# Compressed step schedule for the last node pairs in both dense node pipelines of the two-layer GNN kernel

A Trainium2 kernel in raw Bass, reviewed for correctness before it was run.

## The reference

~~~python
import numpy as np
import jax
import jax.numpy as jnp
def _softmax(x, axis=-1):
    return jax.nn.softmax(x, axis=axis)
def _gelu(x):
    return jax.nn.gelu(x, approximate=True)
def _silu(x):
    return jax.nn.silu(x)
def _sigmoid(x):
    return jax.nn.sigmoid(x)
def _layernorm(x, axis=-1, eps=1e-05):
    m = jnp.mean(x, axis=axis, keepdims=True)
    v = jnp.var(x, axis=axis, keepdims=True)
    return (x - m) / jnp.sqrt(v + eps)
def _scatter_add(tgt, idx, src, axis=0):
    return tgt.at[idx].add(src)
def _segment_sum(src, seg, n):
    return jax.ops.segment_sum(src, seg, n)
kernel_name = 'mk_gnn_resnorm_d2_gnn_r8_fe4812'
def setup_inputs(seed: int=0):
    np.random.seed(seed)
    _w = jnp.asarray
    def _rec_inputs():
        import jax
        import jax.numpy as jnp
        _gk = jax.random.key(seed)
        x = -0.0002117 + 1 * jax.random.normal(jax.random.fold_in(_gk, 1), (12500, 256), jnp.float32)
        src = jax.random.randint(jax.random.fold_in(_gk, 2), (200000,), 0, 12500, jnp.int32)
        dst = jax.random.randint(jax.random.fold_in(_gk, 3), (200000,), 0, 12500, jnp.int32)
        _o = jnp.argsort(dst, stable=True)
        src = src[_o]
        dst = dst[_o]
        edge_weight = jax.random.uniform(jax.random.fold_in(_gk, 13), (200000,), jnp.float32, 0.0, 1)
        return (x, src, dst, edge_weight)
    x, src, dst, edge_weight = _rec_inputs()
    def _L0_gnn_setup():
        import jax, jax.numpy as jnp
        import numpy as np
        N = 12500
        E = 200000
        DIN = 256
        DOUT = 128
        H = 4
        DH = DOUT // H
        ORDER = 1
        EPS = 1e-09
        NEG_SLOPE = 0.2
        def _leaky(x):
            return jnp.where(x >= 0, x, NEG_SLOPE * x)
        key = jax.random.key(seed)
        ks = jax.random.split(key, 8)
        feat_in = jax.random.normal(ks[0], (N, DIN), jnp.float32)
        row = jax.random.randint(ks[1], (E,), 0, N)
        col = jax.random.randint(ks[2], (E,), 0, N)
        adj_vals = jax.random.uniform(ks[3], (E,), jnp.float32)
        W = jax.random.normal(ks[4], (ORDER + 1, H, DIN, DH), jnp.float32) * 0.05
        b = jnp.zeros((ORDER + 1, H, DH), jnp.float32)
        att = jax.random.normal(ks[5], (ORDER, H, 2 * DH), jnp.float32) * 0.05
        scale = jnp.ones((ORDER + 1, H, DH), jnp.float32)
        offset = jnp.zeros((ORDER + 1, H, DH), jnp.float32)
        return {'feat_in': feat_in, 'row': row, 'col': col, 'adj_vals': adj_vals, 'W': W, 'b': b, 'att': att, 'scale': scale, 'offset': offset}
    _L0_gnn_all = _L0_gnn_setup()
    _L0_gnn_in = {k: v for k, v in _L0_gnn_all.items() if k in ('W', 'b', 'att', 'scale', 'offset')}
    del _L0_gnn_all
    def _L1_gnn_setup():
        import jax, jax.numpy as jnp
        import numpy as np
        N_NODES = 1250
        N_EDGES = 40000
        IN_DIM = 256
        OUT_DIM = 256
        LN_EPS = 1e-05
        key = jax.random.key(seed)
        ks = jax.random.split(key, 4)
        x = jax.random.normal(ks[0], (N_NODES, IN_DIM), dtype=jnp.float32)
        edge_index = jax.random.randint(ks[1], (2, N_EDGES), 0, N_NODES, dtype=jnp.int64)
        W_msg = jax.random.normal(ks[2], (2 * IN_DIM, OUT_DIM), dtype=jnp.float32) / np.sqrt(2 * IN_DIM)
        b_msg = jnp.zeros((OUT_DIM,), dtype=jnp.float32)
        W_upd = jax.random.normal(ks[3], (IN_DIM + OUT_DIM, OUT_DIM), dtype=jnp.float32) / np.sqrt(IN_DIM + OUT_DIM)
        b_upd = jnp.zeros((OUT_DIM,), dtype=jnp.float32)
        gamma = jnp.ones((OUT_DIM,), dtype=jnp.float32)
        beta = jnp.zeros((OUT_DIM,), dtype=jnp.float32)
        return {'x': x, 'edge_index': edge_index, 'W_msg': W_msg, 'b_msg': b_msg, 'W_upd': W_upd, 'b_upd': b_upd, 'gamma': gamma, 'beta': beta}
    _L1_gnn_all = _L1_gnn_setup()
    _L1_gnn_in = {k: v for k, v in _L1_gnn_all.items() if k in ('W_msg', 'b_msg', 'W_upd', 'b_upd', 'gamma', 'beta')}
    del _L1_gnn_all
    return {'x': x, 'src': src, 'dst': dst, 'edge_weight': edge_weight, 'L0_gnn_W': _L0_gnn_in['W'], 'L0_gnn_b': _L0_gnn_in['b'], 'L0_gnn_att': _L0_gnn_in['att'], 'L0_gnn_scale': _L0_gnn_in['scale'], 'L0_gnn_offset': _L0_gnn_in['offset'], 'L1_gnn_W_msg': _L1_gnn_in['W_msg'], 'L1_gnn_b_msg': _L1_gnn_in['b_msg'], 'L1_gnn_W_upd': _L1_gnn_in['W_upd'], 'L1_gnn_b_upd': _L1_gnn_in['b_upd'], 'L1_gnn_gamma': _L1_gnn_in['gamma'], 'L1_gnn_beta': _L1_gnn_in['beta']}
def reference(x, src, dst, edge_weight, L0_gnn_W, L0_gnn_b, L0_gnn_att, L0_gnn_scale, L0_gnn_offset, L1_gnn_W_msg, L1_gnn_b_msg, L1_gnn_W_upd, L1_gnn_b_upd, L1_gnn_gamma, L1_gnn_beta):
    import jax
    import jax.numpy as jnp
    def _L0_gnn_ref(feat_in, row, col, adj_vals, W, b, att, scale, offset):
        import jax, jax.numpy as jnp
        import numpy as np
        N = 12500
        E = 200000
        DIN = 256
        DOUT = 128
        H = 4
        DH = DOUT // H
        ORDER = 1
        EPS = 1e-09
        NEG_SLOPE = 0.2
        def _leaky(x):
            return jnp.where(x >= 0, x, NEG_SLOPE * x)
        feat = jax.nn.relu(jnp.einsum('nd,ohdk->ohnk', feat_in, W) + b[:, :, None, :])
        feat_self = feat[0]
        feat_nei = feat[1]
        a_self, a_neigh = (att[0, :, :DH], att[0, :, DH:])
        att_s = _leaky(jnp.einsum('hnk,hk->hn', feat_self, a_self))
        att_n = _leaky(jnp.einsum('hnk,hk->hn', feat_nei, a_neigh))
        edge_w = (att_s[:, row] + att_n[:, col]) * adj_vals
        msgs = edge_w[..., None] * feat_nei[:, col, :]
        agg = jax.vmap(lambda m: jax.ops.segment_sum(m, row, num_segments=N))(msgs)
        feat = jnp.stack([feat_self, agg], axis=0)
        mean = feat.mean(axis=-1, keepdims=True)
        var = feat.var(axis=-1, keepdims=True) + EPS
        feat = (feat - mean) * scale[:, :, None, :] * jax.lax.rsqrt(var) + offset[:, :, None, :]
        per_order = feat.transpose(0, 2, 1, 3).reshape(ORDER + 1, N, H * DH)
        feat_out = jnp.concatenate([per_order[o] for o in range(ORDER + 1)], axis=1)
        return feat_out
    def _L1_gnn_ref(x, edge_index, W_msg, b_msg, W_upd, b_upd, gamma, beta):
        import jax, jax.numpy as jnp
        import numpy as np
        N_NODES = 1250
        N_EDGES = 40000
        IN_DIM = 256
        OUT_DIM = 256
        LN_EPS = 1e-05
        row, col = (edge_index[0], edge_index[1])
        msg_in = jnp.concatenate([x[row], x[col]], axis=-1)
        messages = jax.nn.relu(msg_in @ W_msg + b_msg)
        aggregated = jax.ops.segment_sum(messages, col, num_segments=x.shape[0])
        h = jax.nn.relu(jnp.concatenate([x, aggregated], axis=-1) @ W_upd + b_upd)
        mu = jnp.mean(h, axis=-1, keepdims=True)
        var = jnp.mean(jnp.square(h - mu), axis=-1, keepdims=True)
        return (h - mu) * jax.lax.rsqrt(var + LN_EPS) * gamma + beta
    edge_index = jnp.stack([src, dst])
    x = _layernorm(x + _L0_gnn_ref(x, src, dst, edge_weight, L0_gnn_W, L0_gnn_b, L0_gnn_att, L0_gnn_scale, L0_gnn_offset), axis=-1)
    x = _layernorm(x + _L1_gnn_ref(x, edge_index, L1_gnn_W_msg, L1_gnn_b_msg, L1_gnn_W_upd, L1_gnn_b_upd, L1_gnn_gamma, L1_gnn_beta), axis=-1)
    return x
_drawn_inputs = setup_inputs
def setup_inputs(seed=0):
    import zlib
    import numpy as np
    out = dict(_drawn_inputs(seed))
    spreads = {'L0_gnn_b': (0.0, 0.1),
     'L0_gnn_scale': (1.0, 0.2),
     'L0_gnn_offset': (0.0, 0.1),
     'L1_gnn_b_msg': (0.0, 0.1),
     'L1_gnn_b_upd': (0.0, 0.511),
     'L1_gnn_gamma': (1.0, 0.2),
     'L1_gnn_beta': (0.0, 0.1)}
    factors = {}
    for name, (base, spread) in spreads.items():
        noise = np.random.default_rng([zlib.crc32(name.encode()), seed]).standard_normal(out[name].shape)
        drawn = base * np.exp(spread * noise) if base else spread * noise
        out[name] = jnp.asarray(drawn.astype(out[name].dtype))
    for name, factor in factors.items():
        out[name] = (out[name] * factor).astype(out[name].dtype)
    return out
~~~

## The kernel before

This version passed the check below.

Parts that the change does not touch are left out, as marked.

~~~python
import concourse.bass as bass
from concourse import mybir
from contextlib import ExitStack
f32 = mybir.dt.float32
i32 = mybir.dt.int32
bf16 = mybir.dt.bfloat16
ALU = mybir.AluOpType
ACT = mybir.ActivationFunctionType
AX = mybir.AxisListType
N = 12500
E = 200000
NT = 98
NP = 49
LASTR = N - 97 * 128
NROW = NT * 128
CH = 1563
CROWS = 1664
NS = 1664
NGT = NS // 4
NG = 407
NC = 13
NB = 100
LANES = 125
COLS = 16
CAP = 48
PW = 5 * CAP + 2
LROWS = 19
LC = LROWS * 128
ZROW = NT * LROWS
C_ID, C_IO, C_LT, C_PID, C_STEP, C_DUMP = 0, 128, 256, 384, 385, 398
CW = 399
AW = 12032
A_M = 3
A_ROW = A_M + 2
A_BIAS = A_ROW + 3 + 2 + 15 + 1
A_CNT = A_BIAS + 4
A_FLAG = A_CNT + 2
A_TILE = A_FLAG + 8 + 14 + 2 + 4 + 1
A_CHUNK = A_TILE + 4
A_LOC = A_CHUNK + 10
S_PREP = 10 + 13 + 6
T_CNT = 7
T_TILE = T_CNT + 3 + 14 + 5
T_CHUNK = T_TILE + 3
T_DONE = T_CHUNK + 10
U_KEYS = {"u0": 4, "u1": 3}
U_EDGE = {"u0": 12, "u1": 12}
U_ROOT = 2 + 16
U_NORM = 7 + U_ROOT
U_X1 = 11 + U_ROOT + U_NORM
U_MID = U_X1 + 2
U_FIN = 5 + 2 * U_NORM
FIRSTS = [(2, c0, min(c0 + 4, NC)) for c0 in range(0, NC, 4)]
TABS = [(kind, c0, min(c0 + 4, NC)) for kind in range(2) for c0 in range(0, NC, 4)]
SHARED = {"b_" + n: ("s_" + m, NB) for n, m in (("hs", "oh"), ("me", "pr"), ("mm", "rk"), ("rc", "L"), ("rv", "F"), ("s2", "O"), ("sc", "lb"),
                                                ("sq", "ev"), ("var", "e2"), ("xc", "eq"), ("z", "or"), ("y", "pay"))}
SHARED.update({"d_xt" + g: ("a_xt" + g, 16 * (13 if g == "0" else 12)) for g in "012"})
SHARED.update({"f_" + n: ("d_" + m, NP) for n, m in (("oh", "ar"), ("m", "hs"), ("acc", "me"), ("ag", "xc"), ("qe", "rv"),
                                                     ("ot", "s2"), ("re", "sc"), ("sq", "z"))})
SHARED.update({"g_" + n: ("d_" + m, NP) for n, m in (("re", "re"), ("at", "lk"), ("tr", "u"), ("mm", "mm"), ("sq", "sq"), ("add", "x"),
                                                     ("r1", "rc"), ("v1", "var"), ("h", "as"))})
SHARED.update({"g_gm": ("a_gm", NP)})
# ... lines 63 to 66 left out
def wait(e, sem, v):
    if isinstance(v, int):
        if v > 0:
            e.wait_ge(sem, v)
    else:
        e.wait_ge(sem, v)
def drive(e, total, u, body, head=1, tail=0):
    for j in range(total):
        body(j, j % u, j // u)
def looped(e, total, body, tail=0):
    body(0, 0, 0)
    with e.Fori(1, total - tail) as i:
        body(i, 0, i)
    for j in range(total - tail, total):
        body(j, 0, j)
def owned(g):
    for j in (g // 8 - 1, g // 8):
        if 0 <= j < NP and g - 8 * j < 12:
            yield j, g - 8 * j
LAST_ROW = [33 * (p + 1) + 11 for p in range(NP)]
FIRST_B = [-(-n // 4) + 1 for n in LAST_ROW]
B_STEPS = 22
E_END = FIRST_B[NP - 1] + B_STEPS
FIRST_F = [-(-n // 4) + 3 for n in LAST_ROW]
F_STEPS = 18
F_END = FIRST_F[NP - 1] + F_STEPS
def dense(g, first, steps):
    for p in range(NP):
        if 0 <= g - first[p] < steps:
            yield p, g - first[p]
def sorting(e, body):
    for j in range(NB + 3):
        body(j, j % 4, j // 4, j < NP)
def uses(i, g, d, u):
    return i + ((g - d) // u + 1)
def gate(e, s):
    e.sem_inc(s, 1)
def uses2(i, g, d):
    return i * 2 + ((g - d) // 2 + 1)
def known(j, *conditions):
    return isinstance(j, int) and any(f(j) for f in conditions)
def gnn(nc, x, xT, src, dst, srcB, dstB, ewB, dst0, W0, b0, att, scale, offset, Wm, bm, Wu, bu, gam, bet, cst, out):
    ctx = ExitStack()
    with ctx:
        def sb(name, shape, dt=f32):
            return ctx.enter_context(nc.sbuf_tensor(name, shape, dt))
        sems = {}
        def S(name):
            name = SHARED[name][0] if name in SHARED else name
            if name not in sems:
                sems[name] = ctx.enter_context(nc.semaphore("q_" + name))
            return sems[name]
        def base(name):
            return SHARED[name][1] if name in SHARED else 0
        def waitn(e, name, v):
            if not isinstance(v, int) or v > 0:
                e.wait_ge(S(name), v + base(name))
        def dram(name, shape, dt=f32):
            return nc.dram_tensor(name, shape, dt).ap()
# ... lines 126 to 164 left out
        A = sb("arena", [128, AW])
# ... lines 166 to 169 left out
        def carve(buf, start=0):
            at = [start]
            def take(*shape):
                n = 1
                for s in shape:
                    n *= s
                v = buf[:, at[0]:at[0] + n]
                at[0] += n
                assert at[0] <= buf.shape[1], at[0]
                if len(shape) == 1:
                    return v
# ... lines 181 to 184 left out
        PS = [ctx.enter_context(nc.psum_tensor(f"ps{i}", [128, 512], f32)) for i in range(8)]
# ... lines 186 to 223 left out
        OHS = [b16(take((NT * COLS + 32) // 2)) for _ in range(4)]
        LB = [b16(take(NT // 2)) for _ in range(2)]
        PR = [grid(b16(take(NT * COLS // 2)), NT) for _ in range(2)]
        EQ = [grid(b16(take(120)), COLS - 1) for _ in range(2)]
        RK = grid(b16(take(COLS)), 2)
        OHR = grid(b16(take(CAP * COLS // 2)), CAP)
        PAY = [grid(b16(take(COLS * PW // 2)), PW) for _ in range(2)]
        EV = [take(5 * CAP + 1) for _ in range(2)]
        TK = [take(2 * CAP) for _ in range(2)]
        REC = [take(2 * CAP) for _ in range(4)]
# ... lines 234 to 241 left out
        diag = take(100)
        thr, first, rows, part, lower, flag, wide = (take(1) for _ in range(7))
        ri = take(1).bitcast(i32)
        st, fi, la, nf, bA, bB, dC = (take(100) for _ in range(7))
# ... lines 246 to 260 left out
        TS = [take(2, 256) for _ in range(4)]
        UN = take(2, 128)
# ... lines 263 to 272 left out
        OH = [take(4, 128) for _ in range(2)]
        GB = [take(4, 256) for _ in range(4)]
        XT0B = [take(2, 256) for _ in range(3)]
        X0 = [take(2, 256) for _ in range(2)]
        US = take(2, 128)
        SQ0 = take(2, 128)
        X1 = [take(2, 256) for _ in range(2)]
        XN = take(2, 256)
        XT1 = take(4, 128)
        PB = take(2, 256)
# ... lines 283 to 293 left out
        LBC = [take(512) for _ in range(3)]
        take = carve(tabE[:, :, :, :].rearrange("p a b c -> p (a b c)"))
        OT1 = [take(4, 128) for _ in range(2)]
        UH = [take(2, 256) for _ in range(3)]
        AT = take(4, 128)
        XR = wut[:, :, :]
        def turn(H, ring):
            return ring[H % len(ring)]
        QB = PS[0:3]
        AB = PS[3:7]
        PG = PS[7]
        WU = q4(wm[:, :, :].rearrange("p a b -> p (a b)"))
        WUB = WU[:, 2:4, :]
        GM, BB = attb[:, :], scb[:, :]
# ... lines 308 to 349 left out
        def finished(e):
            for g in range(3):
                e.wait_ge(S(f"g_st{g}"), 16 * (18 if g == 0 else 16))
        def unsorted(e, name, body):
            r = e.alloc_register(name)
# ... lines 355 to 358 left out
        def _(e):
# ... lines 360 to 394 left out
            def loadt(p, buf, j, g):
                waitn(e, p + "_mm", j - 3)
                if known(j, lambda j: j == NP - 1):
                    e.dma_start(buf[g % 4][:, :, 0:128 + LASTR],
                                xT.rearrange("(k p) n -> p k n", p=128)[:, :, j * 256:N]).then_inc(S(f"{p}_xt{g % 4}"), 16)
                else:
                    e.dma_start(buf[g % 4], xT.rearrange("(k p) n -> p k n", p=128)[:, :, bass.ds(j * 256, 256)])\
                     .then_inc(S(f"{p}_xt{g % 4}"), 16)
# ... lines 403 to 420 left out
            e.dma_start(d_tile.rearrange("c p -> p c"), tIe, allow_slow_non_contiguous=True).then_inc(s_tl, 16)
            e.wait_ge(s_tl, 48)
            e.dma_start(trowE[:, :], d_tile).then_inc(s_tl, 16)
            e.wait_ge(S("tb"), T_DONE)
            def columns(j):
                waitn(e, "d_mm", j - 2)
                n = 256 if j < NP - 1 else 128 + LASTR
                e.dma_start(XT0B[j % 3][:, :, 0:n], xT.rearrange("(k p) n -> p k n", p=128)[:, :, j * 256:j * 256 + n])\
                 .then_inc(S(f"d_xt{j % 3}"), 16)
            columns(0)
            columns(1)
            for g in range(E_END):
                for j, o in owned(g):
                    if o == 0 and j + 2 < NP:
                        columns(j + 2)
                    if o == 5:
                        waitn(e, f"d_st{j % 2}", 16 * (j // 2))
                        if j < NP - 1:
                            e.dma_start(X0[j % 2], pair(x, j)).then_inc(S(f"d_in{j % 2}"), 16)
                        else:
                            e.dma_start(X0[j % 2][:, 0, :], x[j * 256:j * 256 + 128, :]).then_inc(S(f"d_in{j % 2}"), 16)
                            e.dma_start(X0[j % 2][0:LASTR, 1, :], x[j * 256 + 128:N, :]).then_inc(S(f"d_in{j % 2}"), 16)
                    if o == 11:
                        waitn(e, "d_x", j + 1)
                        e.dma_start(pair(d_xp, j), X0[j % 2]).then_inc(S(f"d_st{j % 2}"), 16)
                for p, o in dense(g, FIRST_B, B_STEPS):
                    if o == 0:
                        waitn(e, f"d_st{p % 2}", 16 * (p // 2 + 1))
                        waitn(e, "b_s1", 16 * (p - 1))
                        e.dma_start(X1[p % 2], pair(d_xp, p)).then_inc(S(f"b_in{p % 2}"), 16)
                    if o == 14:
                        waitn(e, "b_xb", p + 1)
                        e.dma_start(pair(d_x1, p), X1[p % 2]).then_inc(S("b_s1"), 16)
                    if o == 17:
                        waitn(e, "b_pq", 3 * p + 1)
                        e.dma_start(pair(d_p, p), PB).then_inc(S("b_s3"), 16)
                    if o == 21:
                        waitn(e, "b_pq", 3 * p + 3)
                        e.dma_start(pair(d_u, p), PB).then_inc(S("b_s4"), 16)
            stored_b(e)
            waitn(e, "b_x", NP)
            e.dma_start(WUB, Wu[256:512, :].rearrange("(k p) n -> p k n", p=128)).then_inc(s_w, 16)
            e.dma_start(GM, gam.rearrange("(a n) -> a n", a=1).to_broadcast([128, 256])).then_inc(s_w, 16)
            e.wait_ge(S("lc"), 16)
            def spread(j):
                waitn(e, "f_ot", j - 2)
                e.dma_start(LBC[j % 3], d_loc[4 * j:4 * j + 4, :].rearrange("(o a) b -> o (a b)", o=1).to_broadcast([128, 512]))\
                 .then_inc(S(f"f_l{j % 3}"), 16)
            spread(0)
            spread(1)
            for g in range(F_END):
                if g + 2 < NG:
                    spread(g + 2)
                for p, o in dense(g, FIRST_F, F_STEPS):
                    if o == 0:
                        waitn(e, f"g_st{p % 3}", 16 * (p // 3))
                        e.dma_start(UH[p % 3], pair(d_u, p)).then_inc(S(f"g_in{p % 3}"), 16)
                    if o == 7:
                        waitn(e, "g_add", p)
                        e.dma_start(XR, pair(d_x1, p)).then_inc(S("g_x"), 16)
                    if o == 17:
                        waitn(e, "g_n2", 2 * (p + 1))
                        if p < NP - 1:
                            e.dma_start(pair(out, p), UH[p % 3]).then_inc(S(f"g_st{p % 3}"), 16)
                        else:
                            e.dma_start(out[p * 256:p * 256 + 128, :], UH[p % 3][:, 0, :]).then_inc(S(f"g_st{p % 3}"), 16)
                            e.dma_start(out[p * 256 + 128:N, :], UH[p % 3][0:LASTR, 1, :]).then_inc(S(f"g_st{p % 3}"), 16)
            finished(e)
        @block.gpsimd
        def _(e):
            e.memset(zer[:, :], 0.0).then_inc(s_pad, 1)
            e.memset(padi, -1).then_inc(s_pad, 1)
            e.memset(ones[:, :], 1.0).then_inc(s_pad, 1)
            e.wait_ge(s_A, A_ROW)
            e.indirect_dma_start(out=row_i[0:NT + 1, :], out_offset=None, in_=dst.rearrange("(p c) -> p c", p=125),
                                 in_offset=bass.IndirectOffsetOnAxis(ap=ri[0:NT + 1, :], axis=0)).then_inc(S("Ar"), 16)
            e.wait_ge(s_tab, 16 * 8)
            e.wait_ge(s_A, A_CHUNK)
            for k, (t, d) in enumerate(((dstF, gD.bitcast(i32)), (srcF, gS.bitcast(i32)))):
# ... lines 500 to 528 left out
            for g in range(4):
                e.wait_ge(S(f"a_ts{g}"), 16 * (13 if g == 0 else 12))
            e.wait_ge(S("tb"), T_CHUNK)
            for cc in range(NC):
# ... lines 533 to 553 left out
            def slow():
# ... lines 555 to 597 left out
                def final(j, g, i):
# ... lines 599 to 605 left out
                    if known(j, lambda j: j == NT - 1):
                        e.dma_start(out[(NT - 1) * 128:N, :], vN[0:LASTR, :]).then_inc(S("u_o"), 16)
                    else:
                        e.dma_start(out[bass.ds(j * 128, 128), :], vN).then_inc(S("u_o"), 16)
                looped(e, NT, final, tail=1)
# ... lines 611 to 613 left out
        def _(e):
            e.wait_ge(s_pad, 3)
            for n, (kind, c0, c1) in enumerate(TABS + FIRSTS):
# ... lines 617 to 620 left out
                elif kind == 1:
                    e.activation(tabS[:, c0 * 32:c1 * 32, :], v, ACT.Copy).then_inc(s_At, 1)
                else:
                    e.activation(tabK[:, c0 * 32:c1 * 32, :], v, ACT.Copy).then_inc(s_At, 1)
            def sort(j, g, i, a):
# ... lines 626 to 657 left out
            for n, (kind, c0, c1) in enumerate(TABS):
                e.wait_ge(S("tp"), n + 2)
                v = PS[n % 2][:, 0:(c1 - c0) * 128]
                if kind == 0:
                    e.activation(wi[:, c0 * 128:c1 * 128], v, ACT.Copy).then_inc(S("ta"), 1)
                else:
                    e.activation(tabE[:, c0 * 32:c1 * 32, 1, :], v.rearrange("p (a b) -> p a b", b=4), ACT.Copy).then_inc(S("ta"), 1)
            e.wait_ge(S("tb"), T_DONE)
# ... lines 666 to 697 left out
                    waitn(e, "b_tr", p)
                    waitn(e, "b_rn", p + 1)
                    for b in range(2):
                        e.activation(XN[:, b, :], X1[p % 2][:, b, :], ACT.Identity,
                                     bias=sb2(p, 104 + b, 1), scale=sb2(p, 102 + b, 1)).then_inc(S("b_nm"), 1)
                if o == 14:
                    waitn(e, "b_mm", 3 * p)
                    waitn(e, "b_tr", p + 1)
                    e.activation(XT1, q4(PS[3][:, :]), ACT.Copy).then_inc(S("b_xt"), 1)
                if o == 16:
                    waitn(e, "b_s4", 16 * p)
                    waitn(e, "b_mm", 3 * p + 1)
                    e.activation(PB, q2(PS[3][:, :]), ACT.Copy).then_inc(S("b_pq"), 1)
                if o == 18:
                    waitn(e, "b_mm", 3 * p + 2)
                    e.activation(big[:, 2 * p + 1:2 * p + 3, :], q2(PS[3][:, :]), ACT.Copy).then_inc(S("b_pq"), 1)
                if o == 20:
                    waitn(e, "b_s3", 16 * (p + 1))
                    waitn(e, "b_mm", 3 * p + 3)
                    e.activation(PB, q2(PS[3][:, :]), ACT.Copy).then_inc(S("b_pq"), 1)
            for g in range(E_END):
                if g <= NG:
                    edge0(g, g % 4, g // 4)
                for j, o in owned(g):
                    own(j, o)
                for p, o in dense(g, FIRST_B, B_STEPS):
                    node(p, o)
            stored_b(e)
            def onehot(j):
                waitn(e, "f_ag", 2 * (j - 3))
                for k in range(4):
                    s = e.activation(OH1[j % 4][:, k, :], iota, ACT.Square, bias=tabN[:, j, k:k + 1])
                s.then_inc(S("f_sq"), 1)
                waitn(e, "f_sq", j + 1)
                e.activation(OH1[j % 4], OH1[j % 4], ACT.Relu, scale=-1.0, bias=1.0).then_inc(S("f_oh"), 1)
            onehot(0)
            def node1(p, o):
                u = UH[p % 3]
                if o == 1:
                    waitn(e, "g_mm", p)
                    waitn(e, "g_tr", p + 1)
                    for b in range(2):
                        a = e.activation(AT[:, 2 * b:2 * b + 2, :], q4(PG[:, :])[:, 2 * b:2 * b + 2, :], ACT.Copy,
                                         scale=has[:, 2 * p + b:2 * p + b + 1])
                    a.then_inc(S("g_at"), 1)
                if o == 4:
                    waitn(e, "g_h", p + 1)
                    e.activation(u, u, ACT.Relu).then_inc(S("g_re"), 1)
                if o == 7:
                    waitn(e, "g_v1", p + 1)
                    e.activation(sm(p, 100, 2), sm(p, 98, 2), ACT.Sqrt).then_inc(S("g_sq"), 1)
                if o == 9:
                    waitn(e, "g_a1", 2 * (p + 1))
                    waitn(e, "g_rn", p + 1)
                    for b in range(2):
                        e.activation(u[:, b, :], u[:, b, :], ACT.Identity,
                                     bias=sm(p, 104 + b, 1), scale=sm(p, 102 + b, 1)).then_inc(S("g_n1"), 1)
                if o == 14:
                    waitn(e, "g_v2", p + 1)
                    e.activation(sm(p, 50, 2), sm(p, 48, 2), ACT.Sqrt).then_inc(S("g_sr"), 1)
                if o == 16:
                    waitn(e, "g_rm", p + 1)
                    for b in range(2):
                        e.activation(u[:, b, :], u[:, b, :], ACT.Identity,
                                     bias=sm(p, 54 + b, 1), scale=sm(p, 52 + b, 1)).then_inc(S("g_n2"), 1)
            for g in range(F_END):
                if g + 1 < NG:
                    onehot(g + 1)
                if g < NG:
                    waitn(e, "f_m", 2 * (g + 1))
                    e.activation(G1[g % 8], G1[g % 8], ACT.Relu).then_inc(S("f_re"), 1)
                for p, o in dense(g, FIRST_F, F_STEPS):
                    node1(p, o)
        @block.tensor
        def _(e):
            e.wait_ge(s_pad, 3)
            e.wait_ge(s_A, A_M)
            e.matmul(PS[6][0:NT + 1, 0:1], before[0:125, 0:NT + 1], ones[0:125, 0:1], start=True, stop=True).then_inc(s_Ap, 1)
            e.wait_ge(s_const, 16)
            e.wait_ge(s_A, A_CNT)
            e.matmul(PS[7][:, 0:NT + 1], ones[0:NT + 1, :], diag[0:NT + 1, 0:NT + 1], start=True, stop=True)
            e.matmul(PS[7][:, NT + 1:NT + 2], ones[0:125, :], flag[0:125, :], start=True, stop=True).then_inc(s_Ap, 1)
            for n, (kind, c0, c1) in enumerate(TABS + FIRSTS):
                if c0 == 0 and kind < 2:
                    e.wait_ge(s_A, (A_LOC, A_LOC + 1)[kind])
                wait(e, s_At, n - 1)
                for cc in range(c0, c1):
                    v = (gD, gS)[kind][:, cc, :] if kind < 2 else nf[:, cc:cc + 1].to_broadcast([128, 128])
                    m = e.transpose(PS[n % 2][:, (cc - c0) * 128:(cc - c0 + 1) * 128], v, ident)
                m.then_inc(s_Ap, 1)
            e.wait_ge(s_w, 16 * 13)
            e.wait_ge(s_A, A_BIAS)
            def bias(o, n):
                return e.matmul(o, onesb[0:3, :], b3[0:3, n, :], start=False, stop=True)
            def half(o, t, b, c0, n):
                for k in range(2):
                    e.matmul(o, t[:, k, b * 128:(b + 1) * 128], w0[:, k, c0:c0 + 128], start=(k == 0), stop=False)
# ... lines 795 to 856 left out
            def node(p, o):
# ... lines 858 to 865 left out
                if o in (15, 17, 19):
                    n = (o - 15) // 2
                    waitn(e, "b_xt", p + 1)
                    waitn(e, "b_pq", 3 * p + n)
                    for b in range(2):
                        v = PS[3][:, b * 256:b * 256 + 256]
                        for k in range(2):
                            w = wut[:, k, :] if n == 2 else wm[:, k, n * 256:n * 256 + 256]
                            m = e.matmul(v, XT1[:, 2 * b + k, :], w, start=(k == 0), stop=(n == k == 1))
                        if n != 1:
                            m = bias(v, 1 + n // 2)
                    m.then_inc(S("b_mm"), 1)
            def edge0(j, g, i):
                if not done(j, NG, 1):
                    q = (g - 1) % 2
                    waitn(e, "e_acc", 4 * (j - 2))
                    waitn(e, "e_oh", j)
                    waitn(e, "e_sw", j)
                    for k in range(4):
                        m = e.matmul(PS[4 + 2 * q + k // 2][:, (k % 2) * 256:(k % 2) * 256 + 256],
                                     OH[q][:, k, :], GB[(g - 1) % 4][:, k, :], start=True, stop=True)
                    m.then_inc(S("e_d"), 1)
            for g in range(E_END):
                if g <= NG:
                    edge0(g, g % 4, g // 4)
                for j, o in owned(g):
                    own(j, o)
                for p, o in dense(g, FIRST_B, B_STEPS):
                    node(p, o)
            waitn(e, "b_pq", 3 * NP)
            regs = [e.alloc_register(f"pet{k}") for k in range(4)]
            def edge1(j):
                if 2 <= j < NG + 2:
                    waitn(e, "f_re", j - 1)
                    waitn(e, "f_oh", j - 1)
                    for h in range(2):
                        H = 2 * (j - 2) + h
                        waitn(e, "f_acc", 2 * (H - 3))
                        for k in range(2):
                            m = e.matmul(turn(H, AB)[:, k * 256:k * 256 + 256], OH1[(j - 2) % 4][:, 2 * h + k, :],
                                         G1[(j - 2) % 8][:, 2 * h + k, :], start=True, stop=True)
                        m.then_inc(S("f_ag"), 1)
                if j < NG:
                    e.load(regs, four(trow, j))
                    ts = [e.snap(r, min_val=0, max_val=NT - 1) for r in regs]
                    waitn(e, "f_ot", j + 1)
                    for h in range(2):
                        H = 2 * j + h
                        waitn(e, "f_m", H - 2)
                        for k in range(2):
                            m = e.matmul(turn(H, QB)[:, k * 256:k * 256 + 256], OT1[j % 2][:, 2 * h + k, :],
                                         big[:, ts[2 * h + k] + 1, :], start=True, stop=True)
                        m.then_inc(S("f_qe"), 1)
            def node1(p, o):
                if o == 0:
                    waitn(e, "g_h", p)
                    waitn(e, "f_acc", min(LAST_ROW[p], 4 * NG))
                    for b in range(2):
                        for k in range(2):
                            m = e.transpose(PG[:, (2 * b + k) * 128:(2 * b + k + 1) * 128], big[:, 2 * p + b, k * 128:(k + 1) * 128], ident)
                    m.then_inc(S("g_tr"), 1)
                if o == 2:
                    waitn(e, "g_at", p + 1)
                    if p == 0:
                        e.wait_ge(s_w, 16 * 15)
                    for b in range(2):
                        for k in range(2):
                            m = e.matmul(PG[:, b * 256:(b + 1) * 256], AT[:, 2 * b + k, :], WUB[:, k, :], start=(k == 0), stop=(k == 1))
                    m.then_inc(S("g_mm"), 1)
            for g in range(F_END):
                edge1(g)
                for p, o in dense(g, FIRST_F, F_STEPS):
                    node1(p, o)
            def slow():
                def edges(name):
                    def one(j, g, i):
                        waitn(e, name + "v", j * U_EDGE[name] + 1)
                        e.transpose(PS[0][0:LANES, 0:LANES], ukf[0:LANES, :].to_broadcast([LANES, LANES]), ident[0:LANES, 0:LANES])\
                         .then_inc(S(name + "p"), 1)
                        waitn(e, name + "v", j * U_EDGE[name] + U_EDGE[name] - 1)
                        e.matmul(PS[1][0:LANES, 0:256], uE[0:LANES, 0:LANES], uM[0:LANES, :], start=True, stop=True)\
                         .then_inc(S(name + "p"), 1)
                    looped(e, 1600, one)
                edges("u0")
                e.wait_ge(S("u_l"), 96)
                def middle(j, g, i):
                    waitn(e, "umv", j * U_MID + U_X1)
                    for k in range(2):
                        m = e.transpose(PS[2][:, k * 128:(k + 1) * 128], vN[:, k * 128:(k + 1) * 128], ident)
                    m.then_inc(S("ump"), 1)
                    waitn(e, "umv", j * U_MID + U_MID - 1)
                    for k in range(2):
                        e.matmul(PS[3][:, :], vT[:, k * 128:(k + 1) * 128], wm[:, k, :], start=(k == 0), stop=False)
                    bias(PS[3][:, 0:256], 1).then_inc(S("ump"), 1)
                looped(e, NT, middle)
                edges("u1")
                waitn(e, "u_w", 32)
# ... lines 963 to 976 left out
        def _(e):
# ... lines 978 to 984 left out
            e.wait_ge(s_dl, 64)
            A1(e.tensor_copy(first[0:125, :], dst_i[0:125, 0:1]))
            A1(e.tensor_scalar(before[0:125, :], c[0:125, C_IO:C_IO + 100], 128.0, first[0:125, :], ALU.mult, ALU.is_gt))
            assert n[0] == A_M
            e.wait_ge(s_Ap, 1)
# ... lines 990 to 997 left out
            L = slice(0, LANES)
# ... lines 999 to 1153 left out
            B = slice(0, NT)
# ... lines 1155 to 1215 left out
            def own(j, o):
# ... lines 1217 to 1244 left out
                if o == 9:
                    waitn(e, f"d_in{j % 2}", 16 * (j // 2 + 1) + (16 if j == NP - 1 else 0))
                    e.tensor_tensor(X0[j % 2], X0[j % 2], bc2(ofb[:, :]), ALU.add).then_inc(S("d_of"), 1)
                    waitn(e, "d_z", j + 1)
# ... lines 1249 to 1293 left out
                    e.tensor_tensor(x1[:, :, 128:256], x1[:, :, 128:256], YB, ALU.add).then_inc(S("b_x"), 1)
                    waitn(e, "b_x", p + 1)
                    for b in range(2):
                        e.bn_stats(sb2(p, 80 + 6 * b, 6), x1[:, b, :]).then_inc(S("b_bn"), 1)
                mv = sb2(p, 92, 4).rearrange("p (b t) -> p b t", t=2)
                if o == 9:
                    waitn(e, "b_bn", 2 * (p + 1))
                    for b in range(2):
                        e.bn_aggr(sb2(p, 92 + 2 * b, 2), sb2(p, 80 + 6 * b, 6)).then_inc(S("b_ag"), 1)
                    waitn(e, "b_ag", 2 * (p + 1))
                    e.tensor_scalar(sb2(p, 98, 2), mv[:, :, 1], 1e-5, None, ALU.add).then_inc(S("b_v2"), 1)
                if o == 11:
                    waitn(e, "b_sr", p + 1)
                    e.reciprocal(sb2(p, 102, 2), sb2(p, 100, 2)).then_inc(S("b_r2"), 1)
                    waitn(e, "b_r2", p + 1)
                    e.scalar_tensor_tensor(sb2(p, 104, 2), mv[:, :, 0], -1.0, sb2(p, 102, 2), ALU.mult, ALU.mult).then_inc(S("b_rn"), 1)
                if o == 13:
                    waitn(e, "b_nm", 2 * (p + 1))
                    e.tensor_tensor(x1, XN, bc2(bbt[:, :]), ALU.add).then_inc(S("b_xb"), 1)
            e.wait_ge(S("w2"), 32)
            for g in range(E_END):
                if g <= NG + 1:
                    edge0(g, g % 4, g // 4)
                for j, o in owned(g):
                    own(j, o)
                for p, o in dense(g, FIRST_B, B_STEPS):
                    node(p, o)
            e.wait_ge(S("e_acc"), 4 * NG)
            waitn(e, "b_pq", 3 * NP)
            stored_b(e)
            def fits(j):
                waitn(e, f"f_l{j % 3}", 16 * (j // 3 + 1))
                waitn(e, "f_qe", 2 * (j - 1))
                e.tensor_scalar(OT1[j % 2].rearrange("p a b -> p (a b)"), LBC[j % 3], c[:, C_PID:C_PID + 1], None, ALU.is_equal)\
                 .then_inc(S("f_ot"), 1)
            fits(0)
            def tiles(j):
                if not 3 <= j < NG + 3:
                    return None
                e.load(regs, four(trow, j - 3))
                return [e.snap(r, min_val=0, max_val=NT - 1) for r in regs]
            def add(j, ts, k):
                if ts:
                    H = 2 * (j - 3) + k // 2
                    waitn(e, "f_ag", H + 1)
                    waitn(e, "f_acc", (j - 3) * 4 + k)
                    e.scalar_tensor_tensor(big[:, ts[k], :], big[:, ts[k], :], tabK[:, j - 3, k:k + 1],
                                           turn(H, AB)[:, (k % 2) * 256:(k % 2) * 256 + 256],
                                           ALU.mult, ALU.add).then_inc(S("f_acc"), 1)
            def message(j):
                if j < NG:
# ... lines 1345 to 1349 left out
            def node1(p, o):
# ... lines 1351 to 1355 left out
                if o in (5, 12):
                    waitn(e, "g_re" if o == 5 else "g_add", p + 1)
                    for b in range(2):
                        e.bn_stats(sm(p, 80 + 6 * b if o == 5 else 6 * b, 6), u[:, b, :]).then_inc(S("g_b1" if o == 5 else "g_b2"), 1)
                if o in (6, 13):
                    at, frm, to, n = (92, 80, 98, "1") if o == 6 else (12, 0, 48, "2")
                    waitn(e, "g_b" + n, 2 * (p + 1))
                    for b in range(2):
                        e.bn_aggr(sm(p, at + 2 * b, 2), sm(p, frm + 6 * b, 6)).then_inc(S("g_a" + n), 1)
                    waitn(e, "g_a" + n, 2 * (p + 1))
                    e.tensor_scalar(sm(p, to, 2), sm(p, at, 4).rearrange("p (b t) -> p b t", t=2)[:, :, 1], 1e-5, None,
                                    ALU.add).then_inc(S("g_v" + n), 1)
                if o in (8, 15):
                    at, sq, rc, rn, names = (92, 100, 102, 104, ("g_sq", "g_r1", "g_rn")) if o == 8 else (12, 50, 52, 54, ("g_sr", "g_r2", "g_rm"))
                    waitn(e, names[0], p + 1)
                    e.reciprocal(sm(p, rc, 2), sm(p, sq, 2)).then_inc(S(names[1]), 1)
                    waitn(e, names[1], p + 1)
                    e.scalar_tensor_tensor(sm(p, rn, 2), sm(p, at, 4).rearrange("p (b t) -> p b t", t=2)[:, :, 0], -1.0,
                                           sm(p, rc, 2), ALU.mult, ALU.mult).then_inc(S(names[2]), 1)
                if o == 10:
                    if p == 0:
                        e.wait_ge(s_w, 16 * 15)
                    waitn(e, "g_n1", 2 * (p + 1))
                    e.tensor_tensor(u, u, bc2(GM), ALU.mult).then_inc(S("g_gm"), 1)
                if o == 11:
                    e.wait_ge(S("g_x"), 16 * (p + 1))
                    waitn(e, "g_gm", p + 1)
                    e.tensor_tensor(u, u, XR, ALU.add).then_inc(S("g_add"), 1)
            for g in range(F_END):
                ts = tiles(g)
                add(g, ts, 0)
                if g + 1 < NG:
                    fits(g + 1)
                add(g, ts, 1)
                for p, o in dense(g, FIRST_F, F_STEPS):
                    if p % 2 == 0:
                        node1(p, o)
                add(g, ts, 2)
                for p, o in dense(g, FIRST_F, F_STEPS):
                    if p % 2 == 1:
                        node1(p, o)
                add(g, ts, 3)
                message(g)
            def slow():
                e.wait_ge(S("u_l"), 96)
                def counted(name, j, per):
                    at = [0]
                    def U(ins):
                        at[0] += 1
                        ins.then_inc(S(name), 1)
                        waitn(e, name, j * per + at[0])
                        go(e)
                    return U, at
                def rsqrt(U, v, y, t):
                    U(e.tensor_scalar(t.bitcast(i32), v.bitcast(i32), 1, None, ALU.arith_shift_right))
                    U(e.tensor_scalar(y.bitcast(i32), t.bitcast(i32), -1.0, 1597463007.0, ALU.mult, ALU.add))
                    for _ in range(4):
                        U(e.tensor_tensor(t, y, y, ALU.mult))
                        U(e.tensor_tensor(t, t, v, ALU.mult))
                        U(e.tensor_scalar(t, t, -0.5, 1.5, ALU.mult, ALU.add))
                        U(e.tensor_tensor(y, y, t, ALU.mult))
                def norm(U, buf, to, n, eps):
                    w = 256 // n
                    b = [128, n, w]
# ... lines 1420 to 1431 left out
                def edges(name, key, other):
                    def one(j, g, i):
                        U, at = counted(name + "v", j, U_EDGE[name])
                        waitn(e, name + "s", 16 * j)
                        go(e)
# ... lines 1437 to 1439 left out
                        if name == "u0":
                            U(e.tensor_copy(uwc[L], uW[L, bass.ds(j, 1)]))
                        assert at[0] == U_KEYS[name]
                        waitn(e, name + "p", 2 * j + 1)
                        go(e)
# ... lines 1445 to 1449 left out
                        U(e.tensor_tensor(uix[L], ufl[L], ukf[L], ALU.add))
                        waitn(e, name + "g", (16 if name == "u0" else 32) * (j + 1))
                        go(e)
                        if name == "u0":
                            U(e.tensor_scalar(uM[L], uG[L], uwc[L], None, ALU.mult))
                        else:
                            U(e.tensor_tensor(uM[L], uG[L], uQ[L], ALU.add))
                            U(e.tensor_scalar(uM[L], uM[L], 0.0, None, ALU.max))
                        waitn(e, name + "p", 2 * j + 2)
                        go(e)
                        U(e.tensor_copy(uO[L], PS[1][L, 0:256]))
                        assert at[0] == U_EDGE[name], at
                    looped(e, 1600, one)
                edges("u0", uS, uD)
                def middle(j, g, i):
                    U, at = counted("umv", j, U_MID)
                    waitn(e, "u_m", 32 * (j + 1))
                    go(e)
# ... lines 1468 to 1483 left out
                    norm(U, vX, vN, 1, 1e-5)
                    assert at[0] == U_X1, at
                    waitn(e, "ump", 2 * j + 1)
                    go(e)
# ... lines 1488 to 1490 left out
                    U(e.tensor_copy(vPQ, PS[3][:, :]))
                    assert at[0] == U_MID, at
                looped(e, NT, middle)
                edges("u1", uD, uS)
                def final(j, g, i):
                    U, at = counted("ufv", j, U_FIN)
                    waitn(e, "ufp", 2 * j + 1)
                    go(e)
# ... lines 1499 to 1506 left out
                    norm(U, vN, vN, 1, 1e-5)
                    assert at[0] == U_FIN, at
                waitn(e, "u_w", 32)
                looped(e, NT, final)
            unsorted(e, "dve_u", slow)
_INS = ['x', 'xT', 'src', 'dst', 'srcB', 'dstB', 'ewB', 'dst0', 'L0_gnn_W', 'L0_gnn_b', 'L0_gnn_att', 'L0_gnn_scale', 'L0_gnn_offset',
# ... lines 1513 to 1524 left out
def kernel(**inputs):
# ... lines 1526 to 1535 left out
    for name in _INS:
        a = _np.ascontiguousarray(laid[name] if name in laid else inputs[name])
        arrays[f"in_{name}_dram"] = a
        args.append(nc.dram_tensor(f"in_{name}_dram", a.shape, _mybir.dt.from_np(a.dtype), kind="ExternalInput").ap())
    a = constants()
    arrays["in_cst_dram"] = a
    args.append(nc.dram_tensor("in_cst_dram", a.shape, _mybir.dt.from_np(a.dtype), kind="ExternalInput").ap())
    args.append(nc.dram_tensor("out_0_dram", (N, 256), f32, kind="ExternalOutput").ap())
# ... lines 1544 to 1547 left out
~~~

## The change

Each pair of node tiles runs its dense steps interleaved with the edge groups, one step per group, so the last pairs still have many steps left when the edges run out. The change replaces the fixed `first[p] + o` placement by tables `AT_B` and `AT_F`. In these tables the late pairs take two or three steps per group, so only the final pair is left after the edges end. All engines read the same tables, and the waits inside each step are unchanged.

~~~diff
--- before.py
+++ after.py
@@ -89,12 +89,20 @@
 E_END = FIRST_B[NP - 1] + B_STEPS
 FIRST_F = [-(-n // 4) + 3 for n in LAST_ROW]
 F_STEPS = 18
 F_END = FIRST_F[NP - 1] + F_STEPS
-def dense(g, first, steps):
+def placed(first, steps, hurry):
+    at = {}
     for p in range(NP):
-        if 0 <= g - first[p] < steps:
-            yield p, g - first[p]
+        start, per = hurry.get(p, (steps, 1))
+        for o in range(steps):
+            g = first[p] + (o if o < start else start + (o - start) // per)
+            at.setdefault(g, []).append((p, o))
+    return at
+AT_B = placed(FIRST_B, B_STEPS, {NP - 5: (14, 2), NP - 4: (8, 2), NP - 3: (0, 2), NP - 2: (0, 3)})
+AT_F = placed(FIRST_F, F_STEPS, {NP - 3: (0, 2), NP - 2: (0, 3)})
+def dense(g, at):
+    return at.get(g, ())
 def sorting(e, body):
     for j in range(NB + 3):
         body(j, j % 4, j // 4, j < NP)
 def uses(i, g, d, u):
@@ -442,9 +450,9 @@
                             e.dma_start(X0[j % 2][0:LASTR, 1, :], x[j * 256 + 128:N, :]).then_inc(S(f"d_in{j % 2}"), 16)
                     if o == 11:
                         waitn(e, "d_x", j + 1)
                         e.dma_start(pair(d_xp, j), X0[j % 2]).then_inc(S(f"d_st{j % 2}"), 16)
-                for p, o in dense(g, FIRST_B, B_STEPS):
+                for p, o in dense(g, AT_B):
                     if o == 0:
                         waitn(e, f"d_st{p % 2}", 16 * (p // 2 + 1))
                         waitn(e, "b_s1", 16 * (p - 1))
                         e.dma_start(X1[p % 2], pair(d_xp, p)).then_inc(S(f"b_in{p % 2}"), 16)
@@ -470,9 +478,9 @@
             spread(1)
             for g in range(F_END):
                 if g + 2 < NG:
                     spread(g + 2)
-                for p, o in dense(g, FIRST_F, F_STEPS):
+                for p, o in dense(g, AT_F):
                     if o == 0:
                         waitn(e, f"g_st{p % 3}", 16 * (p // 3))
                         e.dma_start(UH[p % 3], pair(d_u, p)).then_inc(S(f"g_in{p % 3}"), 16)
                     if o == 7:
@@ -719,9 +727,9 @@
                 if g <= NG:
                     edge0(g, g % 4, g // 4)
                 for j, o in owned(g):
                     own(j, o)
-                for p, o in dense(g, FIRST_B, B_STEPS):
+                for p, o in dense(g, AT_B):
                     node(p, o)
             stored_b(e)
             def onehot(j):
                 waitn(e, "f_ag", 2 * (j - 3))
@@ -765,9 +773,9 @@
                     onehot(g + 1)
                 if g < NG:
                     waitn(e, "f_m", 2 * (g + 1))
                     e.activation(G1[g % 8], G1[g % 8], ACT.Relu).then_inc(S("f_re"), 1)
-                for p, o in dense(g, FIRST_F, F_STEPS):
+                for p, o in dense(g, AT_F):
                     node1(p, o)
         @block.tensor
         def _(e):
             e.wait_ge(s_pad, 3)
@@ -889,9 +897,9 @@
                 if g <= NG:
                     edge0(g, g % 4, g // 4)
                 for j, o in owned(g):
                     own(j, o)
-                for p, o in dense(g, FIRST_B, B_STEPS):
+                for p, o in dense(g, AT_B):
                     node(p, o)
             waitn(e, "b_pq", 3 * NP)
             regs = [e.alloc_register(f"pet{k}") for k in range(4)]
             def edge1(j):
@@ -933,9 +941,9 @@
                             m = e.matmul(PG[:, b * 256:(b + 1) * 256], AT[:, 2 * b + k, :], WUB[:, k, :], start=(k == 0), stop=(k == 1))
                     m.then_inc(S("g_mm"), 1)
             for g in range(F_END):
                 edge1(g)
-                for p, o in dense(g, FIRST_F, F_STEPS):
+                for p, o in dense(g, AT_F):
                     node1(p, o)
             def slow():
                 def edges(name):
                     def one(j, g, i):
@@ -1315,9 +1323,9 @@
                 if g <= NG + 1:
                     edge0(g, g % 4, g // 4)
                 for j, o in owned(g):
                     own(j, o)
-                for p, o in dense(g, FIRST_B, B_STEPS):
+                for p, o in dense(g, AT_B):
                     node(p, o)
             e.wait_ge(S("e_acc"), 4 * NG)
             waitn(e, "b_pq", 3 * NP)
             stored_b(e)
@@ -1386,13 +1394,13 @@
                 add(g, ts, 0)
                 if g + 1 < NG:
                     fits(g + 1)
                 add(g, ts, 1)
-                for p, o in dense(g, FIRST_F, F_STEPS):
+                for p, o in dense(g, AT_F):
                     if p % 2 == 0:
                         node1(p, o)
                 add(g, ts, 2)
-                for p, o in dense(g, FIRST_F, F_STEPS):
+                for p, o in dense(g, AT_F):
                     if p % 2 == 1:
                         node1(p, o)
                 add(g, ts, 3)
                 message(g)
~~~

## The check

The check is the build for the chip, then a run in the instruction-level simulator with its race detector on. The run must end, and the outputs must be finite and agree with the reference within bounds. The ways it can end:

A. it passes
B. a data race: two accesses to the same memory (SBUF, PSUM or DRAM) that nothing orders, a PSUM bank conflict among them
C. a semaphore race: a wait that different increments can meet, or an increment or clear that is not ordered with a wait and can change what the wait sees
D. deadlock or hang: instructions wait on each other for ever, whether the build finds the cycle, the simulator stops, or the run times out
E. NaN or inf turns up in an output or on the way
F. wrong values: finite, but they differ from the reference by more than the check allows
G. a read of memory that was never written or still holds another tile's data, or an access out of bounds
H. the build refuses the kernel: no space, an operand or instruction that the hardware rules do not allow, or a check of the builder such as low-precision accumulation
I. the chip stops the program with an error

## The review, before the run

**Placement.** `FIRST_B` for pairs 43 to 48 is 367, 375, 384, 392, 400, 408. `FIRST_F` for pairs 45 to 48 is 386, 394, 402, 410. Pair 48 is not hurried, so `E_END` and `F_END` still cover every step.

**First dense phase, order.** ACT, PE and DVE run `edge0(g)`, then `own`, then the list with p ascending; sync does the same without `edge0`.
- Pair 45 takes steps 8, 9 at group 392, where pair 46 takes 0, 1. Pair 46 ends at 402 and pair 47 at 407. No pair overtakes another.
- `PS[3]`: (45,20) and (46,13) both fall in group 398, with pair 45 first.
- `X1`: the load at (p,0) waits `b_s1` for p-2. Those stores are issued at 389, 395 and 399, before 392, 400 and 408.
- `PB` is still guarded by `b_s3` and `b_s4`.

**First dense phase, `big`.** (p,18) writes `big[:, 2 * p + 1:2 * p + 3, :]`. For pair 47 this moves to group 406, before the edge sums end at 408. It is safe if the layer-0 sums sit in slot t+1, the slots Q replaces. If they sit in slot t, slot 96 is overwritten early and a race follows. The accumulation line is not shown; in-place replacement is the likelier layout.

**Second dense phase, where order inside a group matters.** The engines do not share one order here.
- ACT first runs `waitn(e, "f_m", 2 * (g + 1))` and only then its `node1` steps.
- DVE runs its `node1` steps between the `add` calls and calls `message(g)` last.
- `message` must be what raises `f_m` to 2(g+1): the PE ring wait `waitn(e, "f_m", H - 2)` counts two halves per group.
- So ACT's node steps of group g come after all DVE node steps of group g, for every g < 407. The old table was safe because a DVE step needed an ACT step from the group before.

Pair 46 has `(0, 2)`, so o falls at 394 + o//2.
- Group 394: PE o=0, ACT o=1. No DVE step of pair 46 falls here; safe.
- Group 395: PE o=2, then o=3, presumably DVE reading that product. PE needs `g_at` from group 394, and its `edge1(395)` waits are met by group 394 work; safe.
- Group 396: ACT o=4 and DVE o=5. DVE waits `g_re` >= 47, which ACT raises at (46,4). ACT is held before that at `f_m` >= 794 (plus its base). That needs `message(396)`, which follows (46,5) in the DVE stream.

Neither engine can move. PE and the sync queue then stop behind them.

**A second, independent cycle.** Pair 45 is not hurried, so (45,15) is at 386+15 = 401. (46,15) is at 394+7 = 401 as well.
- DVE takes even pairs first (`if p % 2 == 0`), so (46,15) precedes (45,15).
- `g_r2` then holds 45 from pairs 0 to 44, and the reciprocal makes it 46.
- The next line waits for p+1 = 47. The missing increment belongs to (45,15), later in the same stream.

Even with no ACT/DVE cycle, DVE would block here on its own counter. Pair 47, at three steps per group with g < 407, would repeat the ACT/DVE cycle: o=4 and o=5 share group 403.

**Other second-phase items.**
- `XR`: (46,7) at 397 waits `g_add` 46, and (45,11) is on DVE in the same group with no return dependence.
- `UH`: (47,0) waits `g_st2` 16*15, met by pair 44's store.
- (46,17) precedes (45,17) on sync, but they use different `g_st` semaphores.

**Shapes, dtypes, numerics.** Unchanged: no operand, instruction or tile is new, and the build only sees a reordered stream.

Least trusted: `AT_F` against the DVE loop that places `node1` before `message(g)`.

Chances: A 2, B 6, C 1, D 88, E 0, F 1, G 1, H 1, I 0.

Forecast: D.

## The result

The version deadlocked.

~~~text
DeadlockException: Deadlock detected!
simulate(): machine quiescent with 27 timeline(s) still parked — deadlock:
  core 0 I-107013: parked on SemWait { wait: SyncWait { sync_type: semaphore, id: 200, ant_name: Some("q_d_re"), wait_mode: sem_ge_imm, wait_value: Some(96), wait_reg: None }, receive_overhead_ns: 7 }
  core 0 I-107014: parked on DeviceAcquire { device: Engine { engine: DVE, component: WAIT_STAGE }, role: OTHER, parts: DeviceParts { mask: 65535, mode: 0 } }
  core 0 I-107016: parked on DeviceAcquire { device: Engine { engine: DVE, component: WAIT_STAGE }, role: OTHER, parts: DeviceParts { mask: 65535, mode: 0 } }
  core 0 I-14297: parked on SemWait { wait: SyncWait { sync_type: semaphore, id: 173, ant_name: Some("q_d_xc"), wait_mode: sem_ge_imm, wait_value: Some(841), wait_reg: None }, receive_overhead_ns: 8 }
  core 0 I-2099: parked on SemWait { wait: SyncWait { sync_type: semaphore, id: 130, ant_name: Some("q_d_x"), wait_mode: sem_ge_imm, wait_value: Some(95), wait_reg: None }, receive_overhead_ns: 0 }
  core 0 I-24182: parked on SemWait { wait: SyncWait { sync_type: semaphore, id: 213, ant_name: Some("q_d_hs"), wait_mode: sem_ge_imm, wait_value: Some(843), wait_reg: None }, receive_overhead_ns: 8 }
  core 0 I-24184: parked on DeviceAcquire { device: Engine { engine: Activation, component: WAIT_STAGE }, role: OTHER, parts: DeviceParts { mask: 65535, mode: 0 } }
  core 0 I-24186: parked on DeviceAcquire { device: Engine { engine: Activation, component: WAIT_STAGE }, role: OTHER, parts: DeviceParts { mask: 65535, mode: 0 } }
  core 0 I-24187: parked on DeviceAcquire { device: Engine { engine: Activation, component: WAIT_STAGE }, role: OTHER, parts: DeviceParts { mask: 65535, mode: 0 } }
  core 0 I-24188: parked on DeviceAcquire { device: Engine { engine: Activation, component: WAIT_STAGE }, role: OTHER, parts: DeviceParts { mask: 65535, mode: 0 } }
  core 0 I-24189: parked on DeviceAcquire { device: Engine { engine: Activation, component: WAIT_STAGE }, role: OTHER, parts: DeviceParts { mask: 65535, mode: 0 } }
  core 0 I-24191: parked on DeviceAcquire { device: Engine { engine: Activation, component: WAIT_STAGE }, role: OTHER, parts: DeviceParts { mask: 65535, mode: 0 } }
  core 0 I-24193: parked on DeviceAcquire { device: Engine { engine: Activation, component: WAIT_STAGE }, role: OTHER, parts: DeviceParts { mask: 65535, mode: 0 } }
  core 0 I-24195: parked on DeviceAcquire { device: Engine { engine: Activation, component: WAIT_STAGE }, role: OTHER, parts: DeviceParts { mask: 65535, mode: 0 } }
[cut]
~~~

## The repair

A later version passed the same check. Against the failing version:

~~~diff
--- before.py
+++ after.py
@@ -93,19 +93,19 @@
 def placed(first, steps, hurry):
     at = {}
     for p in range(NP):
         start, per = hurry.get(p, (steps, 1))
         for o in range(steps):
             g = first[p] + (o if o < start else start + (o - start) // per)
             at.setdefault(g, []).append((p, o))
     return at
 AT_B = placed(FIRST_B, B_STEPS, {NP - 5: (14, 2), NP - 4: (8, 2), NP - 3: (0, 2), NP - 2: (0, 3)})
-AT_F = placed(FIRST_F, F_STEPS, {NP - 3: (0, 2), NP - 2: (0, 3)})
+AT_F = placed(FIRST_F, F_STEPS, {NP - 4: (8, 2), NP - 3: (0, 2), NP - 2: (0, 3)})
 def dense(g, at):
     return at.get(g, ())
 def sorting(e, body):
     for j in range(NB + 3):
         body(j, j % 4, j // 4, j < NP)
 def uses(i, g, d, u):
     return i + ((g - d) // u + 1)
 def gate(e, s):
     e.sem_inc(s, 1)
@@ -765,23 +765,23 @@
                     e.activation(sm(p, 50, 2), sm(p, 48, 2), ACT.Sqrt).then_inc(S("g_sr"), 1)
                 if o == 16:
                     waitn(e, "g_rm", p + 1)
                     for b in range(2):
                         e.activation(u[:, b, :], u[:, b, :], ACT.Identity,
                                      bias=sm(p, 54 + b, 1), scale=sm(p, 52 + b, 1)).then_inc(S("g_n2"), 1)
             for g in range(F_END):
                 if g + 1 < NG:
                     onehot(g + 1)
+                for p, o in dense(g, AT_F):
+                    node1(p, o)
                 if g < NG:
                     waitn(e, "f_m", 2 * (g + 1))
                     e.activation(G1[g % 8], G1[g % 8], ACT.Relu).then_inc(S("f_re"), 1)
-                for p, o in dense(g, AT_F):
-                    node1(p, o)
         @block.tensor
         def _(e):
             e.wait_ge(s_pad, 3)
             e.wait_ge(s_A, A_M)
             e.matmul(PS[6][0:NT + 1, 0:1], before[0:125, 0:NT + 1], ones[0:125, 0:1], start=True, stop=True).then_inc(s_Ap, 1)
             e.wait_ge(s_const, 16)
             e.wait_ge(s_A, A_CNT)
             e.matmul(PS[7][:, 0:NT + 1], ones[0:NT + 1, :], diag[0:NT + 1, 0:NT + 1], start=True, stop=True)
             e.matmul(PS[7][:, NT + 1:NT + 2], ones[0:125, :], flag[0:125, :], start=True, stop=True).then_inc(s_Ap, 1)
~~~

## Which parts matter

Each of these was run through the same check:

- only the part of the repair at lines 102 to 102 (from `AT_F = placed(FIRST_F, F_STEPS, {NP - 3: (0, 2), NP - 2: (0, 3)})`) of the failing version: deadlocked, as before
- only the part of the repair at lines 774 to 774 (from `if g < NG:`) of the failing version: failed with a data race ("RaceCondition: Single-core race (core 0) / WRITE(tabE) without proper synchronization with prior op WRITE(tabE) which is Activation instruction #3188, but this WRITE is only synchronized with Activation instructions through #3186. / Prior Instruction I-19973 : ACT Activation wait:S[q_d_u]>=50 out=[dt.float32@tabE_set+2560:[[3328, 128], [1, 256]]] in=[dt.float32@ps7_set:[[512, 128], [1, 256]], 0, dt.float32@has_set:[[98, 128], [1, 1]], 0] func=ActivationFunctionType.Copy ")
- only the part of the repair at lines 777 to 778 (from `for p, o in dense(g, AT_F):`) of the failing version: deadlocked, as before
- the repair without its part at lines 102 to 102 (from `AT_F = placed(FIRST_F, F_STEPS, {NP - 3: (0, 2), NP - 2: (0, 3)})`) of the failing version: deadlocked, as before
- the repair without its part at lines 774 to 774 (from `if g < NG:`) of the failing version: deadlocked, as before
- the repair without its part at lines 777 to 778 (from `for p, o in dense(g, AT_F):`) of the failing version: failed with a data race ("RaceCondition: Single-core race (core 0) / WRITE(tabE) without proper synchronization with prior op WRITE(tabE) which is Activation instruction #3188, but this WRITE is only synchronized with Activation instructions through #3186. / Prior Instruction I-19973 : ACT Activation wait:S[q_d_u]>=50 out=[dt.float32@tabE_set+2560:[[3328, 128], [1, 256]]] in=[dt.float32@ps7_set:[[512, 128], [1, 256]], 0, dt.float32@has_set:[[98, 128], [1, 1]], 0] func=ActivationFunctionType.Copy ")

## Why

**Placement.** `FIRST_F[46]` is ceil(1562/4) + 3 = 394. With `NP - 3: (0, 2)`, steps 4 and 5 of pair 46 both fall in group 394 + 2 = 396. The old table put them in groups 398 and 399.

**Code order in group 396.**
- ACT runs `waitn(e, "f_m", 2 * (g + 1))`, the ReLU of `G1`, and only then its `node1` steps. (46,4) is therefore behind the wait for `f_m` >= 794.
- DVE runs the even pairs' `node1` steps after `add(g, ts, 1)` and calls `message(g)` last. (46,5) is therefore ahead of `message(396)`.

The body of `message` is left out. The ring wait `waitn(e, "f_m", H - 2)` counts two per group; that `message` is what raises `f_m` is inferred.

ACT waits for `message(396)`, which stands behind (46,5) in DVE's stream. DVE at (46,5) waits for `g_re` >= 47, which ACT raises at (46,4), behind its own wait. Neither moves.

**The dump.** `SHARED` gives each of these names a base of 49.
- `q_d_re` 96 = 49 + 47: DVE at (46,5).
- `q_d_hs` 843 = 49 + 794: ACT's wait of group 396.
- `q_d_x` 95 = 49 + 46: `waitn(e, "g_add", p)` for the `XR` load of pair 46. It needs (45,11), which DVE has in group 397.
- `q_d_xc` 841 = 49 + 792 is an `f_ag` count. The waiter's line cannot be told from what is printed.

**A second fault behind the first.** Pair 45 was not hurried, so (45,15) falls at 386 + 15 = 401. (46,15) falls at 394 + 7 = 401. DVE takes even pairs first. (46,15) brings `g_r2` from 45 to 46 and then waits for 47. The missing increment is (45,15), later in the same stream, so DVE blocks on itself.

**The repair.** It has two real parts.
1. Moving ACT's `node1` loop ahead of the `f_m` wait. ACT's steps of group g then need no `message(g)`, and the first cycle is gone.
2. `NP - 4: (8, 2)` in `AT_F`. (45,15) moves to 386 + 8 + 3 = 397 and pair 45 ends at 398, before (46,15).

The runs decide that both are needed. Line 102 alone deadlocks, because the first cycle stays. The repair without line 102, which is the move alone, also deadlocks, which fits the second fault. Its dump is not printed, so the group 401 account rests on the code.

The other four runs split the move in half. With the insertion at 774 but not the deletion, ACT runs every node step twice. The reported race fits that: `tabE_set+2560` is `AT` (1024 words of `OT1`, 1536 of `UH`), and `q_d_u` >= 50 is `g_tr` >= 1, so the prior write is (0,1). With the deletion alone, ACT never runs the steps and the kernel deadlocks. These four outcomes belong to the split, not to further faults.

Both parts cure the order itself and silence nothing. `AT_B` and its loops stand unchanged in the passing version and have no part in the failure.

**Not settled.** Whether pair 47's `(0, 3)` alone would hang was not run. By the code, (47,4) and (47,5) share group 403 and would repeat the first cycle.

## On a chip

It would hang on a chip as well (not run there): the skill's "Trainium Architecture — The Big Picture" says engines run their own streams and synchronise only through semaphores, and here each engine's missing increment stands behind its own wait. "Debugging Trainium Hangs" lists an unsatisfiable set of semaphore waits as a cause of hangs, so the run would end in an execution timeout.

## The review in hindsight

The review was right in letter and place. The deciding step was noting that "The engines do not share one order here": ACT's node steps stand behind the `f_m` wait, while DVE's stand before `message(g)`. With the group numbers worked out, it named `f_m` >= 794 against `g_re` >= 47 in group 396. The dump shows exactly these two with the base of 49 added.

It also named the hang behind the first, with (46,15) ahead of (45,15) in group 401. The run of the repair without line 102 still deadlocked, which supports it.

It treated `message` as the raiser of `f_m` although the body is left out, and gave the PE ring wait as the reason. The dump and the repair agree with that inference.

The doubt about `big` in the first dense phase stayed open with a chance of 6 for a race. The passing version keeps `AT_B` unchanged, so the check found no race there.

## What to carry to other kernels

When steps that used to fall one per group are packed into the same group, write out each engine's order inside that group. A dependence between engines that was safe across groups can close a cycle with a wait at the head of one engine's group and an increment at the tail of another's. Check also that items sharing one counting semaphore keep their order on the engine that increments it, above all where a loop is split by parity. A second deadlock can hide behind the first, so test each part of a fix without the other.
